# Reworked prologue: split weight load, reordered weight products, staggered loads and bias adds

A Trainium2 kernel in raw Bass, reviewed for correctness before it was run.

## The reference

~~~python
import numpy as np
import jax
import jax.numpy as jnp
def _softmax(x, axis=-1):
    return jax.nn.softmax(x, axis=axis)
def _gelu(x):
    return jax.nn.gelu(x, approximate=True)
def _silu(x):
    return jax.nn.silu(x)
def _sigmoid(x):
    return jax.nn.sigmoid(x)
def _layernorm(x, axis=-1, eps=1e-05):
    m = jnp.mean(x, axis=axis, keepdims=True)
    v = jnp.var(x, axis=axis, keepdims=True)
    return (x - m) / jnp.sqrt(v + eps)
def _scatter_add(tgt, idx, src, axis=0):
    return tgt.at[idx].add(src)
def _segment_sum(src, seg, n):
    return jax.ops.segment_sum(src, seg, n)
kernel_name = 'mk_conv_seq_d1_conv_nchw256_r2_2ba782'
def setup_inputs(seed: int=0):
    np.random.seed(seed)
    _w = jnp.asarray
    def _rec_inputs():
        import jax
        import jax.numpy as jnp
        _gk = jax.random.key(seed)
        x = -0.0002928 + 1 * jax.random.normal(jax.random.fold_in(_gk, 1), (4, 128, 32, 32), jnp.float32)
        return x
    x = _rec_inputs()
    def _L0_conv_setup():
        import jax, jax.numpy as jnp
        import numpy as np
        GN_GROUPS = 8
        GN_EPS = 1e-05
        def _group_norm(x, w, b):
            B, C, H, W = x.shape
            g = x.reshape(B, GN_GROUPS, C // GN_GROUPS, H * W)
            mean = g.mean(axis=(2, 3), keepdims=True)
            var = g.var(axis=(2, 3), keepdims=True)
            g = (g - mean) * jax.lax.rsqrt(var + GN_EPS)
            h = g.reshape(B, C, H * W)
            return h * w[None, :, None] + b[None, :, None]
        key = jax.random.key(seed)
        ks = jax.random.split(key, 11)
        B, C, H, W = (4, 128, 32, 32)
        s = 1.0 / np.sqrt(C)
        inp = {'x': jax.random.normal(ks[0], (B, C, H, W), dtype=jnp.float32), 'gn_w': jnp.ones((C,), jnp.float32), 'gn_b': jnp.zeros((C,), jnp.float32), 'qw': jax.random.normal(ks[1], (C, C), jnp.float32) * s, 'qb': jnp.zeros((C,), jnp.float32), 'kw': jax.random.normal(ks[2], (C, C), jnp.float32) * s, 'kb': jnp.zeros((C,), jnp.float32), 'vw': jax.random.normal(ks[3], (C, C), jnp.float32) * s, 'vb': jnp.zeros((C,), jnp.float32), 'pw': jax.random.normal(ks[4], (C, C), jnp.float32) * s, 'pb': jnp.zeros((C,), jnp.float32)}
        return inp
    _L0_conv_all = _L0_conv_setup()
    _L0_conv_in = {k: v for k, v in _L0_conv_all.items() if k in ('gn_w', 'gn_b', 'qw', 'qb', 'kw', 'kb', 'vw', 'vb', 'pw', 'pb')}
    del _L0_conv_all
    return {'x': x, 'L0_conv_gn_w': _L0_conv_in['gn_w'], 'L0_conv_gn_b': _L0_conv_in['gn_b'], 'L0_conv_qw': _L0_conv_in['qw'], 'L0_conv_qb': _L0_conv_in['qb'], 'L0_conv_kw': _L0_conv_in['kw'], 'L0_conv_kb': _L0_conv_in['kb'], 'L0_conv_vw': _L0_conv_in['vw'], 'L0_conv_vb': _L0_conv_in['vb'], 'L0_conv_pw': _L0_conv_in['pw'], 'L0_conv_pb': _L0_conv_in['pb']}
def reference(x, L0_conv_gn_w, L0_conv_gn_b, L0_conv_qw, L0_conv_qb, L0_conv_kw, L0_conv_kb, L0_conv_vw, L0_conv_vb, L0_conv_pw, L0_conv_pb):
    import jax
    import jax.numpy as jnp
    def _L0_conv_ref(x, gn_w, gn_b, qw, qb, kw, kb, vw, vb, pw, pb):
        import jax, jax.numpy as jnp
        import numpy as np
        GN_GROUPS = 8
        GN_EPS = 1e-05
        def _group_norm(x, w, b):
            B, C, H, W = x.shape
            g = x.reshape(B, GN_GROUPS, C // GN_GROUPS, H * W)
            mean = g.mean(axis=(2, 3), keepdims=True)
            var = g.var(axis=(2, 3), keepdims=True)
            g = (g - mean) * jax.lax.rsqrt(var + GN_EPS)
            h = g.reshape(B, C, H * W)
            return h * w[None, :, None] + b[None, :, None]
        B, C, H, W = x.shape
        h = _group_norm(x, gn_w, gn_b)
        q = jnp.einsum('oc,bcn->bon', qw, h) + qb[None, :, None]
        k = jnp.einsum('oc,bcn->bon', kw, h) + kb[None, :, None]
        v = jnp.einsum('oc,bcn->bon', vw, h) + vb[None, :, None]
        attn = jnp.einsum('bcn,bcm->bnm', q, k) / jnp.sqrt(jnp.asarray(C, x.dtype))
        attn = jax.nn.softmax(attn, axis=-1)
        out = jnp.einsum('bnm,bcm->bcn', attn, v)
        out = jnp.einsum('oc,bcn->bon', pw, out) + pb[None, :, None]
        return x + out.reshape(B, C, H, W)
    def _gn(v, G=32, eps=1e-05):
        B_, C_, H_, W_ = v.shape
        g = v.reshape(B_, G, C_ // G, H_, W_)
        m = jnp.mean(g, axis=(2, 3, 4), keepdims=True)
        s = jnp.var(g, axis=(2, 3, 4), keepdims=True)
        return ((g - m) / jnp.sqrt(s + eps)).reshape(v.shape)
    def _ln_c(v, eps=1e-06):
        m = jnp.mean(v, axis=1, keepdims=True)
        s = jnp.var(v, axis=1, keepdims=True)
        return (v - m) / jnp.sqrt(s + eps)
    def _ln_t(v, eps=1e-05):
        m = jnp.mean(v, axis=-1, keepdims=True)
        s = jnp.var(v, axis=-1, keepdims=True)
        return (v - m) / jnp.sqrt(s + eps)
    def _to_tokens(v):
        B_, C_, H_, W_ = v.shape
        return v.reshape(B_, C_, H_ * W_).transpose(0, 2, 1)
    def _from_tokens(t, like):
        B_, C_, H_, W_ = like.shape
        return t.transpose(0, 2, 1).reshape(B_, C_, H_, W_)
    x = _L0_conv_ref(x, L0_conv_gn_w, L0_conv_gn_b, L0_conv_qw, L0_conv_qb, L0_conv_kw, L0_conv_kb, L0_conv_vw, L0_conv_vb, L0_conv_pw, L0_conv_pb)
    return x
_drawn_inputs = setup_inputs
def setup_inputs(seed=0):
    import zlib
    import numpy as np
    out = dict(_drawn_inputs(seed))
    spreads = {'L0_conv_gn_w': (1.0, 0.2),
     'L0_conv_gn_b': (0.0, 0.1),
     'L0_conv_qb': (0.0, 0.734),
     'L0_conv_kb': (0.0, 0.8),
     'L0_conv_vb': (0.0, 0.1),
     'L0_conv_pb': (0.0, 0.1)}
    factors = {}
    for name, (base, spread) in spreads.items():
        noise = np.random.default_rng([zlib.crc32(name.encode()), seed]).standard_normal(out[name].shape)
        drawn = base * np.exp(spread * noise) if base else spread * noise
        out[name] = jnp.asarray(drawn.astype(out[name].dtype))
    for name, factor in factors.items():
        out[name] = (out[name] * factor).astype(out[name].dtype)
    return out
~~~

## The kernel before

This version passed the check below.

~~~python
from contextlib import ExitStack
import concourse.bass as bass
from concourse import mybir
from concourse.alu_op_type import AluOpType as ALU
F32 = mybir.dt.float32
F32R = mybir.dt.float32r
ACT = mybir.ActivationFunctionType
P = 128
Q = 32
NQ = P // Q
GROUPS = 8
EPS = 1e-5
BANK = 512
GC = 4
LAG = 7
VSPLIT = (3, 3, 2)
def build(nc, x, vectors, weights, out):
    B, C, N = x.shape
    CH = N // P
    KT = N // P
    CQ = GC * Q
    HALVES = N // BANK
    PT = KT // 2
    VP = len(VSPLIT)
    VFIRST = [sum(VSPLIT[:k]) for k in range(VP)]
    SCALE = float(C) ** -0.5
    CPG = C // GROUPS
    STEPS = B * CH
    L = B - 1
    NG = STEPS // GC
    MOVED_GROUPS = NG - 1
    DIRECT = GC * MOVED_GROUPS
    UNITS = GC * MOVED_GROUPS
    UW = 2 * CQ
    PN = 2 * P
    PW1 = P + 1
    assert B == 4 and C == P and HALVES == 2 and CH == 8 and KT == CH and sum(VSPLIT) == KT
    with ExitStack() as ctx:
        def sb(name, shape, dt=F32):
            return ctx.enter_context(nc.sbuf_tensor(name, shape, dt))
        def psum(name, shape):
            return ctx.enter_context(nc.psum_tensor(name, shape, F32))
        def sem(name):
            return ctx.enter_context(nc.semaphore(name))
        w_in = sb("w_in", [P, 4, P])
        QW, KW, PW, VW = range(4)
        cols = sb("cols", [P, 6])
        GNW, GNB, QB, KB, VB, PB = range(6)
        ident = sb("ident", [P, P])
        group_mean = sb("group_mean", [P, P])
        deviation = sb("deviation", [P, P])
        minus_half = sb("minus_half", [P, 1])
        warm = sb("warm", [P, 1])
        wa_hi = sb("wa_hi", [P, P], F32R)
        wa_lo = sb("wa_lo", [P, P], F32R)
        wpv = sb("wpv", [P, P + 3])
        g_bias = wpv[:, P + 1:P + 2]
        row_const = wpv[:, P + 2:P + 3]
        out_bias = sb("out_bias", [P, 1])
        bn = sb("bn", [P, HALVES, 6])
        chan = sb("chan", [P, 2])
        neg_mean = sb("neg_mean", [P, 1])
        cvar = sb("cvar", [P, 1])
        gvar = sb("gvar", [P, 1])
        rstd = sb("rstd", [P, 1])
        gscale = sb("gscale", [P, 1])
        gshift = sb("gshift", [P, 1])
        h = sb("h", [P, N])
        h_hi = sb("h_hi", [P, 2, N], F32R)
        h_lo = sb("h_lo", [P, 2, N], F32R)
        g_hi = sb("g_hi", [P, N], F32R)
        g_lo = sb("g_lo", [P, N], F32R)
        v = sb("v", [P, 3, KT, P])
        row_term = sb("row_term", [P, 2, CH])
        s_sb = sb("s_sb", [P, 3, N])
        rowmin = sb("rowmin", [P, CH])
        den = sb("den", [P, 2, GC])
        rden = sb("rden", [P, 2, GC])
        rden_bc = sb("rden_bc", [P, 2, BANK])
        xb = sb("xb", [P, B, N])
        pT = sb("pT", [P, 2, NQ, KT, CQ])
        blocks = [sb("blocks0", [P, NQ, KT, GC, Q]), sb("blocks1", [P, NQ, KT, GC, Q])]
        x_sb = sb("x_sb", [P, B, N])
        pair_T = sb("pair_T", [P, 2, KT, 2, P])
        S = psum("S", [P, 2, N])
        ACC = psum("ACC", [P, 2, BANK])
        A0 = psum("A0", [P, BANK])
        A1 = psum("A1", [P, BANK])
        pair_out = [ACC[:, 1, 0:PN], S[:, 1, 0:PN]]
        PROD_V, PROD_ROW, PROD_G, PROD_C, PROD_B = 0, P, P + 1, P + 2, P + 3
        product_a = S[:, 0, 0:P]
        x0_loaded = [sem(f"x0_loaded{f}") for f in range(HALVES)]
        x1_loaded, xs_loaded, w_loaded, cols_loaded = map(sem, ("x1_loaded", "xs_loaded", "w_loaded", "cols_loaded"))
        ident_ready, gm_ready, dev_ready, half_ready = map(sem, ("ident_ready", "gm_ready", "dev_ready", "half_ready"))
        prod_psum, wa_hi_ready, wa_lo_ready = map(sem, ("prod_psum", "wa_hi_ready", "wa_lo_ready"))
        wpv_ready, bias_ready = map(sem, ("wpv_ready", "bias_ready"))
        bn_ready, chan_ready, dmean_psum, neg_mean_ready = map(sem, ("bn_ready", "chan_ready", "dmean_psum", "neg_mean_ready"))
        cvar_ready, gvar_psum, gvar_ready, rstd_ready = map(sem, ("cvar_ready", "gvar_psum", "gvar_ready", "rstd_ready"))
        gscale_ready, gshift_ready = map(sem, ("gscale_ready", "gshift_ready"))
        h0_ready = [sem(f"h0_ready{f}") for f in range(HALVES)]
        h_ready, h_hi_ready, h0_lo_ready, h_lo_ready = map(sem, ("h_ready", "h_hi_ready", "h0_lo_ready", "h_lo_ready"))
        g0_hi_first, g0_lo_first = map(sem, ("g0_hi_first", "g0_lo_first"))
        g_psum, g_hi_ready, g_lo_ready = map(sem, ("g_psum", "g_hi_ready", "g_lo_ready"))
        v_psum, v_ready, row_ready = map(sem, ("v_psum", "v_ready", "row_ready"))
        xb_ready = sem("xb_ready")
        scores_psum, rowmin_ready, probs_ready, blocks_ready = map(sem, ("scores_psum", "rowmin_ready", "probs_ready", "blocks_ready"))
        moved = [[sem(f"moved{k}_{a}") for a in range(NQ)] for k in range(2)]
        MOVED = 16 * NQ
        part_done = sem("part_done")
        rden_ready, bc_psum, bc_ready = map(sem, ("rden_ready", "bc_psum", "bc_ready"))
        normed_ready, out_ready, stored = map(sem, ("normed_ready", "out_ready", "stored"))
        tp_psum, pair_done = map(sem, ("tp_psum", "pair_done"))
        pair_ready = [sem(f"pair_ready{f}") for f in range(HALVES)]
        pair_normed, pair_out_ready = map(sem, ("pair_normed", "pair_out_ready"))
        block = ctx.enter_context(nc.Block())
        @block.sync
        def _(sp):
            def move_group(g):
                sp.wait_ge(blocks_ready, GC * (g + 1))
                if g > 1:
                    sp.wait_ge(part_done, GC * (g - 1))
                for a in range(NQ):
                    for j in range(NQ):
                        sp.dma_start(pT[Q * j:Q * (j + 1), g % 2, a].rearrange("p t n -> p (t n)"),
                                     blocks[g % 2][Q * a:Q * (a + 1), j].rearrange("p t c q -> p (t c q)"))\
                          .then_inc(moved[g % 2][a], 16)
            def store_group(g):
                sp.wait_ge(out_ready, g + 1)
                b, f = g // 2, g % 2
                sp.dma_start(out[b, :, BANK * f:BANK * (f + 1)], xb[:, b, BANK * f:BANK * (f + 1)]).then_inc(stored, 16)
            for f in range(HALVES):
                cs = slice(BANK * f, BANK * (f + 1))
                sp.dma_start(x_sb[:, 0, cs], x[0, :, cs]).then_inc(x0_loaded[f], 16)
            sp.dma_start(x_sb[:, 1, :], x[1]).then_inc(x1_loaded, 16)
            sp.dma_start(x_sb[:, 2:B, :], x[2:B].rearrange("b c n -> c b n")).then_inc(xs_loaded, 16)
            for g in range(MOVED_GROUPS):
                move_group(g)
                if g > 2:
                    store_group(g - 3)
            for g in range(MOVED_GROUPS - 3, MOVED_GROUPS - 1):
                store_group(g)
            for r in range(2):
                sp.wait_ge(pair_out_ready, r + 1)
                cs = slice(BANK + PN * r, BANK + PN * (r + 1))
                sp.dma_start(out[L, :, cs], xb[:, L, cs]).then_inc(stored, 16)
                if r == 0:
                    store_group(MOVED_GROUPS - 1)
            sp.wait_ge(stored, 16 * (MOVED_GROUPS + 2))
        @block.tensor
        def _(pe):
            def group_deviations(b):
                pe.wait_ge(chan_ready, b + 1)
                if b > 1:
                    pe.wait_ge(bc_ready, 2 * b - 3)
                pe.matmul(A0[:, 0:1], deviation[:, :], chan[:, 0:1], start=True, stop=True).then_inc(dmean_psum, 1)
            def group_vars(b):
                pe.wait_ge(cvar_ready, b + 1)
                pe.wait_ge(neg_mean_ready, b + 1)
                pe.matmul(A0[:, 2:3], group_mean[:, :], cvar[:, :], start=True, stop=True).then_inc(gvar_psum, 1)
            def query_key_products():
                pe.wait_ge(w_loaded, 16)
                pe.wait_ge(cols_loaded, 16)
                pe.matmul(product_a, w_in[:, QW, :], w_in[:, KW, :], start=True, stop=True).then_inc(prod_psum, 1)
                pe.matmul(A1[:, PROD_G:PROD_G + 1], w_in[:, KW, :], cols[:, QB:QB + 1], start=True, stop=True)
                pe.matmul(A1[:, PROD_ROW:PROD_ROW + 1], w_in[:, QW, :], cols[:, KB:KB + 1], start=True, stop=True)
                pe.matmul(A1[:, PROD_C:PROD_C + 1], cols[:, QB:QB + 1].to_broadcast([P, P]), cols[:, KB:KB + 1], start=True, stop=True)
            def value_products():
                pe.matmul(A1[:, PROD_V:PROD_V + P], w_in[:, VW, :], w_in[:, PW, :], start=True, stop=True)
                pe.matmul(A1[:, PROD_B:PROD_B + 1], w_in[:, PW, :], cols[:, VB:VB + 1], start=True, stop=True).then_inc(prod_psum, 1)
            def keep_warm(n):
                for _ in range(n):
                    pe.matmul(S[:, 0, BANK:BANK + P], ident[:, :], ident[:, :], start=True, stop=True)
            def project_g(b, f):
                to = ACC[:, f, :] if b == 0 else A1[:, :]
                cs = slice(BANK * f, BANK * (f + 1))
                if b == 0:
                    pe.wait_ge(wa_hi_ready, 1)
                    pe.wait_ge(wa_lo_ready, 1)
                else:
                    pe.wait_ge(v_ready, VP * b if f == 0 else VP * b + 2)
                    pe.wait_ge(row_ready, VP * b if f == 0 else VP * b + 2)
                pe.wait_ge(h_hi_ready, HALVES * b + f + 1)
                pe.matmul(to, wa_hi[:, :], h_hi[:, b % 2, cs], start=True, stop=False)
                pe.matmul(to, wa_lo[:, :], h_hi[:, b % 2, cs], start=False, stop=False)
                if b == 0:
                    pe.wait_ge(h0_lo_ready, f + 1)
                else:
                    pe.wait_ge(h_lo_ready, b)
                pe.matmul(to, wa_hi[:, :], h_lo[:, b % 2, cs], start=False, stop=True).then_inc(g_psum, 1)
            def value_tiles(b, k):
                if b == 0 and k == 0:
                    pe.wait_ge(wpv_ready, 2)
                    pe.wait_ge(bias_ready, 1)
                    pe.wait_ge(h0_ready[0], 1)
                elif k == 0 or k == 2 and b > 0:
                    pe.wait_ge(h_ready, b)
                    pe.wait_ge(g_lo_ready, HALVES * b + 1 + k // 2)
                else:
                    if b == 0 and k == 1:
                        pe.wait_ge(h0_ready[1], 1)
                    pe.wait_ge(v_ready, VP * b + k)
                    pe.wait_ge(row_ready, VP * b + k)
                for u in range(VSPLIT[k]):
                    t = VFIRST[k] + u
                    last = pe.matmul(A1[:, PW1 * u:PW1 * (u + 1)], h[:, P * t:P * (t + 1)], wpv[:, 0:PW1], start=True, stop=True)
                last.then_inc(v_psum, 1)
            def scores(c):
                b, i = c // CH, c % CH
                if c == 0:
                    pe.wait_ge(g0_hi_first, 1)
                    pe.wait_ge(g0_lo_first, 1)
                    pe.wait_ge(wa_lo_ready, 1)
                    pe.wait_ge(h_hi_ready, HALVES)
                    pe.wait_ge(h0_lo_ready, HALVES)
                elif i == 0 or c == 1 or i == GC:
                    half = 2 if i == GC else 1
                    pe.wait_ge(g_hi_ready, HALVES * b + half)
                    pe.wait_ge(g_lo_ready, HALVES * b + half)
                if c > 1:
                    pe.wait_ge(rowmin_ready, c - 1)
                qs = slice(P * i, P * (i + 1))
                for f in range(HALVES):
                    ks = slice(BANK * f, BANK * (f + 1))
                    pe.matmul(S[:, c % 2, ks], g_hi[:, qs], h_hi[:, b % 2, ks], start=True, stop=False)
                    pe.matmul(S[:, c % 2, ks], g_hi[:, qs], h_lo[:, b % 2, ks], start=False, stop=False)
                for f in range(HALVES):
                    ks = slice(BANK * f, BANK * (f + 1))
                    last = pe.matmul(S[:, c % 2, ks], g_lo[:, qs], h_hi[:, b % 2, ks], start=False, stop=True)
                last.then_inc(scores_psum, 1)
            def broadcast_rden(g):
                pe.wait_ge(rden_ready, g + 1)
                if g < NG - 2:
                    if g > 0:
                        pe.wait_ge(bc_ready, g)
                    pe.wait_ge(gvar_ready, min(g // 2 + g % 2 + 2, B))
                    to = A0
                else:
                    pe.wait_ge(rowmin_ready, STEPS - 1)
                    to = S[:, 0, BANK * (g % 2):BANK * (g % 2 + 1)]
                for c in range(GC):
                    last = pe.transpose(to[:, P * c:P * (c + 1)], rden[:, g % 2, c:c + 1].to_broadcast([P, P]), ident[:, :])
                last.then_inc(bc_psum, 1)
            def value_part(m):
                g, u = m // GC, m % GC
                b, pair, half = g // 2, u // 2, u % 2
                if u == 0:
                    pe.wait_ge(v_ready, VP * (b + 1))
                    if g > 1:
                        pe.wait_ge(normed_ready, g - 1)
                    if g == 0:
                        pe.wait_ge(g_lo_ready, HALVES)
                if half == 0:
                    for a in (2 * pair, 2 * pair + 1):
                        pe.wait_ge(moved[g % 2][a], MOVED * (g // 2 + 1))
                to = ACC[:, g % 2, UW * pair:UW * (pair + 1)].rearrange("p (a n) -> p a n", a=2)
                for w in range(PT):
                    t = PT * half + w
                    last = pe.matmul(to, v[:, b % 3, t, :], pT[:, g % 2, 2 * pair:2 * pair + 2, t, :], start=(t == 0), stop=(t == KT - 1))
                last.then_inc(part_done, 1)
            def transpose_probs(c):
                pe.wait_ge(probs_ready, c + 1)
                for f in range(HALVES):
                    to = (A1, A0)[f]
                    if c == DIRECT and f == 0:
                        pe.wait_ge(v_ready, VP * B)
                        pe.wait_ge(row_ready, VP * B)
                    if c == DIRECT and f == 1:
                        pe.wait_ge(bc_ready, NG - 2)
                    if c > DIRECT:
                        pe.wait_ge(pair_ready[f], c - DIRECT)
                    for w in range(PT):
                        t = PT * f + w
                        last = pe.transpose(to[:, P * w:P * (w + 1)], s_sb[:, c % 3, P * t:P * (t + 1)], ident[:, :])
                    last.then_inc(tp_psum, 1)
            def value_pair(r):
                for f in range(HALVES):
                    pe.wait_ge(pair_ready[f], 2 * (r + 1))
                pe.wait_ge(normed_ready, MOVED_GROUPS - 1)
                to = pair_out[r]
                for t in range(KT):
                    last = pe.matmul(to, v[:, L % 3, t, :], pair_T[:, r, t].rearrange("p d q -> p (d q)"), start=(t == 0), stop=(t == KT - 1))
                last.then_inc(pair_done, 1)
            pe.wait_ge(ident_ready, 2)
            keep_warm(8)
            pe.wait_ge(dev_ready, 1)
            group_deviations(0)
            query_key_products()
            group_vars(0)
            value_products()
            keep_warm(6)
            project_g(0, 0)
            value_tiles(0, 0)
            for c in range(STEPS):
                b, i = c // CH, c % CH
                scores(c)
                if i == 0:
                    value_tiles(b, 1)
                    if b < L:
                        group_deviations(b + 1)
                if i == 1:
                    project_g(b, 1)
                    if b < L:
                        group_vars(b + 1)
                if i == 2:
                    value_tiles(b, 2)
                    if b > 0:
                        broadcast_rden(2 * b - 1)
                if i == 6 and b < L:
                    project_g(b + 1, 0)
                    broadcast_rden(2 * b)
                if i == 7 and b < L:
                    value_tiles(b + 1, 0)
                if c > DIRECT:
                    transpose_probs(c - 1)
                if LAG <= c < UNITS + LAG:
                    value_part(c - LAG)
            value_part(STEPS - LAG)
            transpose_probs(STEPS - 1)
            for m in range(STEPS - LAG + 1, UNITS):
                value_part(m)
            broadcast_rden(NG - 2)
            broadcast_rden(NG - 1)
            value_pair(0)
            value_pair(1)
        @block.scalar
        def _(act):
            def normalize_hi(b, f0, f1):
                act.wait_ge(gshift_ready, b + 1)
                if b > 1:
                    act.wait_ge(scores_psum, CH * (b - 1))
                cs = slice(BANK * f0, BANK * f1)
                act.activation(h_hi[:, b % 2, cs], x_sb[:, b, cs], ACT.Identity, bias=gshift[:, :], scale=gscale[:, :])\
                   .then_inc(h_hi_ready, f1 - f0)
            def normalize(b):
                act.wait_ge(v_psum, VP * b)
                act.activation(h[:, :], x_sb[:, b, :], ACT.Identity, bias=gshift[:, :], scale=gscale[:, :]).then_inc(h_ready, 1)
            def round_g(b, f):
                act.wait_ge(g_psum, HALVES * b + f + 1)
                if b > 0:
                    act.wait_ge(scores_psum, CH * (b - 1) + GC * (f + 1))
                if b == 0 and f == 0:
                    act.wait_ge(g0_lo_first, 1)
                    act.activation(g_hi[:, P:BANK], ACC[:, 0, P:BANK], ACT.Identity, bias=g_bias).then_inc(g_hi_ready, 1)
                    return
                frm = ACC[:, f, :] if b == 0 else A1[:, :]
                act.activation(g_hi[:, BANK * f:BANK * (f + 1)], frm, ACT.Identity, bias=g_bias).then_inc(g_hi_ready, 1)
            def round_first_g():
                act.wait_ge(g_psum, 1)
                act.wait_ge(wpv_ready, 1)
                act.activation(g_hi[:, 0:P], ACC[:, 0, 0:P], ACT.Identity, bias=g_bias).then_inc(g0_hi_first, 1)
            def copy_v(b, k):
                act.wait_ge(v_psum, VP * b + k + 1)
                if b > 2:
                    act.wait_ge(part_done, CH * (b - 2))
                n = VSPLIT[k]
                act.copy(v[:, b % 3, VFIRST[k]:VFIRST[k] + n, :],
                         A1[:, 0:PW1 * n].rearrange("p (t c) -> p t c", t=n)[:, :, 0:P]).then_inc(v_ready, 1)
            def exponentials(c):
                g, k = c // GC, c % GC
                act.wait_ge(rowmin_ready, c + 1)
                if g > 1 and k == 0:
                    act.wait_ge(rden_ready, g - 1)
                act.activation(s_sb[:, c % 3, :], s_sb[:, c % 3, :], ACT.Exp, bias=rowmin[:, c % CH:c % CH + 1], scale=-1.0,
                               accum_out=den[:, g % 2, k:k + 1]).then_inc(probs_ready, 1)
            def copy_rden(g):
                act.wait_ge(bc_psum, g + 1)
                if g > 1:
                    act.wait_ge(out_ready, g - 1)
                act.copy(rden_bc[:, g % 2, :], A0[:, :] if g < NG - 2 else S[:, 0, BANK * (g % 2):BANK * (g % 2 + 1)]).then_inc(bc_ready, 1)
            def copy_pair(c):
                r, d = (c - DIRECT) // 2, c % 2
                act.wait_ge(tp_psum, HALVES * (c - DIRECT) + 1)
                act.copy(pair_T[:, r, 0:PT, d, :], A1[:, :].rearrange("p (t q) -> p t q", t=PT)).then_inc(pair_ready[0], 1)
            act.dma_start(cols[:, :], vectors).then_inc(cols_loaded, 16)
            act.dma_start(w_in[:, :, :], weights.rearrange("n a b -> a n b")).then_inc(w_loaded, 16)
            act.wait_ge(half_ready, 1)
            act.activation(warm[:, :], minus_half[:, :], ACT.Exp)
            act.wait_ge(prod_psum, 1)
            act.mul(wa_hi[:, :], product_a, -SCALE).then_inc(wa_hi_ready, 1)
            act.wait_ge(prod_psum, 2)
            act.mul(wpv[:, P:P + 3], A1[:, PROD_ROW:PROD_ROW + 3], -SCALE).then_inc(wpv_ready, 1)
            act.copy(wpv[:, 0:P], A1[:, PROD_V:PROD_V + P]).then_inc(wpv_ready, 1)
            act.activation(out_bias[:, :], A1[:, PROD_B:PROD_B + 1], ACT.Identity, bias=cols[:, PB:PB + 1]).then_inc(bias_ready, 1)
            for f in range(HALVES):
                normalize_hi(0, f, f + 1)
            round_first_g()
            round_g(0, 0)
            copy_v(0, 0)
            for c in range(STEPS):
                b, i = c // CH, c % CH
                if i == 0:
                    copy_v(b, 1)
                if i == 1:
                    round_g(b, 1)
                if i == 2:
                    copy_v(b, 2)
                if i == 3 and b < L:
                    normalize_hi(b + 1, 0, HALVES)
                if i == 4 and b < L:
                    normalize(b + 1)
                if i == 5 and b > 0:
                    if b < L:
                        copy_rden(2 * b - 1)
                if i == 3 and b == L:
                    copy_rden(2 * b - 1)
                if i == 7 and b < L:
                    copy_rden(2 * b)
                if i == 6 and b < L:
                    round_g(b + 1, 0)
                if i == 7 and b < L:
                    copy_v(b + 1, 0)
                if c > DIRECT:
                    copy_pair(c - 1)
                exponentials(c)
            copy_pair(STEPS - 1)
            copy_rden(NG - 2)
            copy_rden(NG - 1)
        @block.vector
        def _(dve):
            def half_stats(b, f):
                if b == 0:
                    dve.wait_ge(x0_loaded[f], 16)
                else:
                    dve.wait_ge(x1_loaded if b == 1 else xs_loaded, 16)
                    dve.wait_ge(chan_ready, b)
                dve.bn_stats(bn[:, f, :], x_sb[:, b, BANK * f:BANK * (f + 1)]).then_inc(bn_ready, 1)
            def channel_stats(b):
                dve.wait_ge(bn_ready, HALVES * (b + 1))
                if b > 0:
                    dve.wait_ge(dmean_psum, b)
                    dve.wait_ge(cvar_ready, b)
                    dve.wait_ge(neg_mean_ready, b)
                dve.bn_aggr(chan[:, :], bn[:, :, :].rearrange("p a b -> p (a b)")).then_inc(chan_ready, 1)
            def channel_vars(b):
                dve.wait_ge(dmean_psum, b + 1)
                if b > 0:
                    dve.wait_ge(gvar_psum, b)
                    dve.wait_ge(gshift_ready, b)
                dve.scalar_tensor_tensor(cvar[:, :], A0[:, 0:1], A0[:, 0:1], chan[:, 1:2], ALU.mult, ALU.add).then_inc(cvar_ready, 1)
                dve.tensor_tensor(neg_mean[:, :], A0[:, 0:1], chan[:, 0:1], ALU.subtract).then_inc(neg_mean_ready, 1)
            def group_var(b):
                dve.wait_ge(gvar_psum, b + 1)
                if b > 0:
                    dve.wait_ge(rstd_ready, b)
                dve.tensor_scalar(gvar[:, :], A0[:, 2:3], EPS, None, ALU.add).then_inc(gvar_ready, 1)
            def shift(b):
                dve.wait_ge(gscale_ready, b + 1)
                dve.wait_ge(neg_mean_ready, b + 1)
                if b > 1:
                    dve.wait_ge(h_ready, b - 1)
                    dve.wait_ge(h_hi_ready, HALVES * b)
                if b == 1:
                    dve.wait_ge(h0_ready[1], 1)
                    dve.wait_ge(h_hi_ready, HALVES)
                dve.scalar_tensor_tensor(gshift[:, :], neg_mean[:, :], gscale[:, :], cols[:, GNB:GNB + 1], ALU.mult, ALU.add)\
                   .then_inc(gshift_ready, 1)
            def split_h0(f):
                dve.wait_ge(h0_ready[f], 1)
                dve.wait_ge(h_hi_ready, f + 1)
                cs = slice(BANK * f, BANK * (f + 1))
                dve.tensor_tensor(h_lo[:, 0, cs], h[:, cs], h_hi[:, 0, cs].bitcast(F32), ALU.subtract).then_inc(h0_lo_ready, 1)
            def split_g(b, f):
                dve.wait_ge(g_hi_ready, HALVES * b + f + 1)
                cs = slice(BANK * f, BANK * (f + 1))
                if b == 0 and f == 0:
                    dve.scalar_tensor_tensor(g_lo[:, P:BANK], ACC[:, 0, P:BANK], g_bias, g_hi[:, P:BANK].bitcast(F32), ALU.add, ALU.subtract)\
                       .then_inc(g_lo_ready, 1)
                    return
                frm = ACC[:, f, :] if b == 0 else A1[:, :]
                dve.scalar_tensor_tensor(g_lo[:, cs], frm, g_bias, g_hi[:, cs].bitcast(F32), ALU.add, ALU.subtract)\
                   .then_inc(g_lo_ready, 1)
            def split_first_g():
                dve.wait_ge(g0_hi_first, 1)
                dve.scalar_tensor_tensor(g_lo[:, 0:P], ACC[:, 0, 0:P], g_bias, g_hi[:, 0:P].bitcast(F32), ALU.add, ALU.subtract)\
                   .then_inc(g0_lo_first, 1)
            def row_terms(b, k):
                n, t0 = VSPLIT[k], VFIRST[k]
                tiles = A1[:, 0:PW1 * n].rearrange("p (t c) -> p t c", t=n)
                dve.wait_ge(v_ready, VP * b + k + 1)
                if b > 1:
                    dve.wait_ge(rowmin_ready, CH * (b - 1))
                dve.tensor_scalar(row_term[:, b % 2, t0:t0 + n], tiles[:, :, P], row_const, None, ALU.add).then_inc(row_ready, 1)
            def drain_scores(c):
                b, i = c // CH, c % CH
                dve.wait_ge(scores_psum, c + 1)
                if i in VFIRST:
                    dve.wait_ge(row_ready, VP * b + VFIRST.index(i) + 1)
                if c > 2:
                    if c - 3 < DIRECT:
                        dve.wait_ge(blocks_ready, c - 2)
                    else:
                        dve.wait_ge(tp_psum, HALVES * (c - 2 - DIRECT))
                dve.tensor_scalar(s_sb[:, c % 3, :], S[:, c % 2, :], row_term[:, b % 2, i:i + 1], None, ALU.add, ALU.min,
                                  accum_out=rowmin[:, i:i + 1]).then_inc(rowmin_ready, 1)
            def transpose_blocks(c):
                g, k = c // GC, c % GC
                dve.wait_ge(probs_ready, c + 1)
                if g > 1 and k == 0:
                    for a in range(NQ):
                        dve.wait_ge(moved[g % 2][a], MOVED * (g // 2))
                dve.transpose(blocks[g % 2][:, :, :, k, :].rearrange("p j t q -> p t j q"),
                              s_sb[:, c % 3, :].rearrange("p (t j q) -> p t j q", t=KT, j=NQ)).then_inc(blocks_ready, 1)
            def invert_denominators(g):
                dve.wait_ge(probs_ready, GC * (g + 1))
                if g > 1:
                    dve.wait_ge(bc_psum, g - 1)
                dve.reciprocal(rden[:, g % 2, :], den[:, g % 2, :]).then_inc(rden_ready, 1)
            def divide(g):
                dve.wait_ge(part_done, GC * (g + 1))
                dve.wait_ge(bc_ready, g + 1)
                by_rden = rden_bc[:, g % 2, :].rearrange("p (c a q) -> p a c q", c=GC, a=NQ)
                dve.tensor_tensor(by_rden, ACC[:, g % 2, :].rearrange("p (a c q) -> p a c q", a=NQ, c=GC), by_rden, ALU.mult)\
                   .then_inc(normed_ready, 1)
            def copy_pair(c):
                r, d = (c - DIRECT) // 2, c % 2
                dve.wait_ge(tp_psum, HALVES * (c - DIRECT) + 2)
                dve.tensor_copy(pair_T[:, r, PT:KT, d, :], A0[:, :].rearrange("p (t q) -> p t q", t=PT)).then_inc(pair_ready[1], 1)
            def finish_pair(r):
                dve.wait_ge(bc_ready, NG)
                dve.wait_ge(pair_done, r + 1)
                cs = slice(PN * r, PN * (r + 1))
                xs = xb[:, L, BANK + PN * r:BANK + PN * (r + 1)]
                dve.tensor_tensor(rden_bc[:, 1, cs], pair_out[r], rden_bc[:, 1, cs], ALU.mult).then_inc(pair_normed, 1)
                dve.wait_ge(pair_normed, r + 1)
                dve.tensor_tensor(xs, rden_bc[:, 1, cs], xs, ALU.add).then_inc(pair_out_ready, 1)
            dve.memset(minus_half[:, :], -0.5).then_inc(half_ready, 1)
            half_stats(0, 0)
            half_stats(0, 1)
            channel_stats(0)
            channel_vars(0)
            group_var(0)
            half_stats(1, 0)
            dve.wait_ge(wa_hi_ready, 1)
            dve.scalar_tensor_tensor(wa_lo[:, :], product_a, -SCALE, wa_hi[:, :].bitcast(F32), ALU.mult, ALU.subtract)\
               .then_inc(wa_lo_ready, 1)
            dve.wait_ge(cols_loaded, 16)
            shift(0)
            cs0 = slice(0, BANK)
            dve.wait_ge(gshift_ready, 1)
            dve.tensor_scalar(h[:, cs0], x_sb[:, 0, cs0], gscale[:, :], gshift[:, :], ALU.mult, ALU.add).then_inc(h0_ready[0], 1)
            split_h0(0)
            split_h0(1)
            dve.wait_ge(wpv_ready, 1)
            split_first_g()
            split_g(0, 0)
            row_terms(0, 0)
            half_stats(1, 1)
            channel_stats(1)
            for c in range(STEPS):
                b, i = c // CH, c % CH
                if i == 1 and b < L:
                    channel_vars(b + 1)
                if i == 2 and b < L:
                    group_var(b + 1)
                if i == 3 and b < L:
                    shift(b + 1)
                if c > LAG + GC - 1 and (c - LAG) % GC == 0:
                    divide((c - LAG) // GC - 1)
                drain_scores(c)
                if 0 < c <= DIRECT:
                    transpose_blocks(c - 1)
                if c % GC == 0 and c > 0:
                    invert_denominators(c // GC - 1)
                if i == 0:
                    row_terms(b, 1)
                if i == 1:
                    split_g(b, 1)
                if i == 2:
                    row_terms(b, 2)
                if i == 6 and b < L:
                    split_g(b + 1, 0)
                if i == 7 and b < L:
                    row_terms(b + 1, 0)
                if i == 7 and b < L - 1:
                    half_stats(b + 2, 0)
                    half_stats(b + 2, 1)
                    channel_stats(b + 2)
                if c > DIRECT:
                    copy_pair(c - 1)
            invert_denominators(NG - 1)
            copy_pair(STEPS - 1)
            divide(MOVED_GROUPS - 1)
            finish_pair(0)
            finish_pair(1)
        @block.gpsimd
        def _(pool):
            def group_scale(b):
                pool.wait_ge(gvar_ready, b + 1)
                if b == 1:
                    pool.wait_ge(h0_ready[0], 1)
                    pool.wait_ge(h_hi_ready, HALVES)
                if b > 1:
                    pool.wait_ge(h_ready, b - 1)
                    pool.wait_ge(h_hi_ready, HALVES * b)
                pool.tensor_tensor(rstd[:, :], gvar[:, :], minus_half[:, :], ALU.pow).then_inc(rstd_ready, 1)
                pool.wait_ge(rstd_ready, b + 1)
                pool.tensor_tensor(gscale[:, :], rstd[:, :], cols[:, GNW:GNW + 1], ALU.mult).then_inc(gscale_ready, 1)
            def split_h(b):
                pool.wait_ge(h_ready, b)
                pool.wait_ge(h_hi_ready, HALVES * (b + 1))
                if b > 1:
                    pool.wait_ge(scores_psum, CH * (b - 1))
                pool.tensor_tensor(h_lo[:, b % 2, :], h[:, :], h_hi[:, b % 2, :].bitcast(F32), ALU.subtract).then_inc(h_lo_ready, 1)
            def add_bias(b):
                if b == 0:
                    pool.wait_ge(bias_ready, 1)
                else:
                    pool.wait_ge(x1_loaded if b == 1 else xs_loaded, 16)
                pool.tensor_scalar(xb[:, b, :], x_sb[:, b, :], 1.0, out_bias[:, :], ALU.mult, ALU.add).then_inc(xb_ready, 1)
            def add_residual(g):
                b, f = g // 2, g % 2
                pool.wait_ge(normed_ready, g + 1)
                pool.wait_ge(xb_ready, b + 1)
                xs = xb[:, b, BANK * f:BANK * (f + 1)]
                pool.tensor_tensor(xs, rden_bc[:, g % 2, :], xs, ALU.add).then_inc(out_ready, 1)
            pool.memset(ident[:, :], 0.0).then_inc(ident_ready, 1)
            pool.wait_ge(ident_ready, 1)
            pool.affine_select(out=ident[:, :], in_=ident[:, :], compare_op=ALU.not_equal, fill=1.0, base=0,
                               pattern=[[-1, P]], channel_multiplier=1).then_inc(ident_ready, 1)
            gm = group_mean[:, :].rearrange("p (g c) -> p g c", g=GROUPS)
            pool.memset(group_mean[:, :], 1.0 / CPG).then_inc(gm_ready, 1)
            pool.wait_ge(gm_ready, 1)
            pool.affine_select(out=gm, in_=gm, compare_op=ALU.is_ge, fill=0.0, base=0,
                               pattern=[[-CPG, GROUPS], [0, CPG]], channel_multiplier=1).then_inc(gm_ready, 1)
            pool.wait_ge(gm_ready, 2)
            pool.affine_select(out=gm, in_=gm, compare_op=ALU.is_ge, fill=0.0, base=CPG - 1,
                               pattern=[[CPG, GROUPS], [0, CPG]], channel_multiplier=-1).then_inc(gm_ready, 1)
            pool.wait_ge(ident_ready, 2)
            pool.wait_ge(gm_ready, 3)
            pool.tensor_tensor(deviation[:, :], ident[:, :], group_mean[:, :], ALU.subtract).then_inc(dev_ready, 1)
            pool.wait_ge(half_ready, 1)
            pool.wait_ge(cols_loaded, 16)
            group_scale(0)
            pool.wait_ge(gshift_ready, 1)
            pool.tensor_scalar(h[:, BANK:N], x_sb[:, 0, BANK:N], gscale[:, :], gshift[:, :], ALU.mult, ALU.add)\
                .then_inc(h0_ready[1], 1)
            for c in range(STEPS):
                b, i = c // CH, c % CH
                if i == 2 and b < L:
                    group_scale(b + 1)
                if c == 0:
                    add_bias(0)
                    add_bias(1)
                if c == 3:
                    add_bias(2)
                    add_bias(3)
                if i == 4 and b < L:
                    split_h(b + 1)
                if c > LAG + GC - 1 and (c - LAG) % GC == 0:
                    add_residual((c - LAG) // GC - 1)
            add_residual(MOVED_GROUPS - 1)
def kernel(x, L0_conv_gn_w, L0_conv_gn_b, L0_conv_qw, L0_conv_qb, L0_conv_kw, L0_conv_kb,
           L0_conv_vw, L0_conv_vb, L0_conv_pw, L0_conv_pb):
    import numpy as np
    import concourse.bacc as bacc
    from concourse.bass_utils import run_bass_kernel_spmd
    B, C, H, W = x.shape
    given = {
        "x": np.asarray(x).reshape(B, C, H * W),
        "vectors": np.stack([L0_conv_gn_w, L0_conv_gn_b, L0_conv_qb, L0_conv_kb, L0_conv_vb, L0_conv_pb], axis=1),
        "weights": np.stack([L0_conv_qw, L0_conv_kw, np.transpose(L0_conv_pw), L0_conv_vw]),
    }
    arrays = {name: np.ascontiguousarray(a) for name, a in given.items()}
    nc = bacc.Bacc("TRN2", target_bir_lowering=False, num_devices=1)
    ins = {n: nc.dram_tensor(n, a.shape, mybir.dt.from_np(a.dtype), kind="ExternalInput").ap()
           for n, a in arrays.items()}
    out = nc.dram_tensor("out", arrays["x"].shape, F32, kind="ExternalOutput").ap()
    build(nc, **ins, out=out)
    got = run_bass_kernel_spmd(nc, [arrays], core_ids=[0])
    return got.results[0]["out"].reshape(B, C, H, W)
~~~

## The change

The change shortens the start-up of the attention kernel. The query and key weights are loaded by their own DMA, so the query-key product can start before the value and projection weights and the bias columns arrive. The x[1] load is held back until the first half of x[0] is in. Batch 1 statistics move ahead of the first g split on VectorE, the four bias adds are spread over the first steps on GpSimd, and a few extra warming matmuls fill TensorE's waits.

~~~diff
--- before.py
+++ after.py
@@ -130,8 +130,9 @@
                 sp.dma_start(out[b, :, BANK * f:BANK * (f + 1)], xb[:, b, BANK * f:BANK * (f + 1)]).then_inc(stored, 16)
             for f in range(HALVES):
                 cs = slice(BANK * f, BANK * (f + 1))
                 sp.dma_start(x_sb[:, 0, cs], x[0, :, cs]).then_inc(x0_loaded[f], 16)
+            sp.wait_ge(x0_loaded[0], 16)
             sp.dma_start(x_sb[:, 1, :], x[1]).then_inc(x1_loaded, 16)
             sp.dma_start(x_sb[:, 2:B, :], x[2:B].rearrange("b c n -> c b n")).then_inc(xs_loaded, 16)
             for g in range(MOVED_GROUPS):
                 move_group(g)
@@ -156,18 +157,20 @@
             def group_vars(b):
                 pe.wait_ge(cvar_ready, b + 1)
                 pe.wait_ge(neg_mean_ready, b + 1)
                 pe.matmul(A0[:, 2:3], group_mean[:, :], cvar[:, :], start=True, stop=True).then_inc(gvar_psum, 1)
-            def query_key_products():
+            def query_key_product():
                 pe.wait_ge(w_loaded, 16)
+                pe.matmul(product_a, w_in[:, QW, :], w_in[:, KW, :], start=True, stop=True).then_inc(prod_psum, 1)
+            def bias_products():
                 pe.wait_ge(cols_loaded, 16)
-                pe.matmul(product_a, w_in[:, QW, :], w_in[:, KW, :], start=True, stop=True).then_inc(prod_psum, 1)
+                pe.wait_ge(w_loaded, 32)
                 pe.matmul(A1[:, PROD_G:PROD_G + 1], w_in[:, KW, :], cols[:, QB:QB + 1], start=True, stop=True)
                 pe.matmul(A1[:, PROD_ROW:PROD_ROW + 1], w_in[:, QW, :], cols[:, KB:KB + 1], start=True, stop=True)
                 pe.matmul(A1[:, PROD_C:PROD_C + 1], cols[:, QB:QB + 1].to_broadcast([P, P]), cols[:, KB:KB + 1], start=True, stop=True)
-            def value_products():
-                pe.matmul(A1[:, PROD_V:PROD_V + P], w_in[:, VW, :], w_in[:, PW, :], start=True, stop=True)
-                pe.matmul(A1[:, PROD_B:PROD_B + 1], w_in[:, PW, :], cols[:, VB:VB + 1], start=True, stop=True).then_inc(prod_psum, 1)
+                pe.matmul(A1[:, PROD_B:PROD_B + 1], w_in[:, PW, :], cols[:, VB:VB + 1], start=True, stop=True)
+            def value_product():
+                pe.matmul(A1[:, PROD_V:PROD_V + P], w_in[:, VW, :], w_in[:, PW, :], start=True, stop=True).then_inc(prod_psum, 1)
             def keep_warm(n):
                 for _ in range(n):
                     pe.matmul(S[:, 0, BANK:BANK + P], ident[:, :], ident[:, :], start=True, stop=True)
             def project_g(b, f):
@@ -283,12 +286,15 @@
             pe.wait_ge(ident_ready, 2)
             keep_warm(8)
             pe.wait_ge(dev_ready, 1)
             group_deviations(0)
-            query_key_products()
+            keep_warm(1)
+            query_key_product()
             group_vars(0)
-            value_products()
-            keep_warm(6)
+            keep_warm(1)
+            bias_products()
+            value_product()
+            keep_warm(7)
             project_g(0, 0)
             value_tiles(0, 0)
             for c in range(STEPS):
                 b, i = c // CH, c % CH
@@ -371,11 +377,12 @@
                 r, d = (c - DIRECT) // 2, c % 2
                 act.wait_ge(tp_psum, HALVES * (c - DIRECT) + 1)
                 act.copy(pair_T[:, r, 0:PT, d, :], A1[:, :].rearrange("p (t q) -> p t q", t=PT)).then_inc(pair_ready[0], 1)
             act.dma_start(cols[:, :], vectors).then_inc(cols_loaded, 16)
-            act.dma_start(w_in[:, :, :], weights.rearrange("n a b -> a n b")).then_inc(w_loaded, 16)
+            act.dma_start(w_in[:, 0:2, :], weights[0:2].rearrange("n a b -> a n b")).then_inc(w_loaded, 16)
             act.wait_ge(half_ready, 1)
             act.activation(warm[:, :], minus_half[:, :], ACT.Exp)
+            act.dma_start(w_in[:, 2:4, :], weights[2:4].rearrange("n a b -> a n b")).then_inc(w_loaded, 16)
             act.wait_ge(prod_psum, 1)
             act.mul(wa_hi[:, :], product_a, -SCALE).then_inc(wa_hi_ready, 1)
             act.wait_ge(prod_psum, 2)
             act.mul(wpv[:, P:P + 3], A1[:, PROD_ROW:PROD_ROW + 3], -SCALE).then_inc(wpv_ready, 1)
@@ -539,14 +546,14 @@
             dve.wait_ge(gshift_ready, 1)
             dve.tensor_scalar(h[:, cs0], x_sb[:, 0, cs0], gscale[:, :], gshift[:, :], ALU.mult, ALU.add).then_inc(h0_ready[0], 1)
             split_h0(0)
             split_h0(1)
+            half_stats(1, 1)
+            channel_stats(1)
             dve.wait_ge(wpv_ready, 1)
             split_first_g()
             split_g(0, 0)
             row_terms(0, 0)
-            half_stats(1, 1)
-            channel_stats(1)
             for c in range(STEPS):
                 b, i = c // CH, c % CH
                 if i == 1 and b < L:
                     channel_vars(b + 1)
@@ -637,14 +644,10 @@
             for c in range(STEPS):
                 b, i = c // CH, c % CH
                 if i == 2 and b < L:
                     group_scale(b + 1)
-                if c == 0:
-                    add_bias(0)
-                    add_bias(1)
-                if c == 3:
-                    add_bias(2)
-                    add_bias(3)
+                if c in (1, 3, 6, 7):
+                    add_bias((1, 3, 6, 7).index(c))
                 if i == 4 and b < L:
                     split_h(b + 1)
                 if c > LAG + GC - 1 and (c - LAG) % GC == 0:
                     add_residual((c - LAG) // GC - 1)
~~~

## The check

The check is the build for the chip, then a run in the instruction-level simulator with its race detector on. The run must end, and the outputs must be finite and agree with the reference within bounds. The ways it can end:

A. it passes
B. a data race: two accesses to the same memory (SBUF, PSUM or DRAM) that nothing orders, a PSUM bank conflict among them
C. a semaphore race: a wait that different increments can meet, or an increment or clear that is not ordered with a wait and can change what the wait sees
D. deadlock or hang: instructions wait on each other for ever, whether the build finds the cycle, the simulator stops, or the run times out
E. NaN or inf turns up in an output or on the way
F. wrong values: finite, but they differ from the reference by more than the check allows
G. a read of memory that was never written or still holds another tile's data, or an access out of bounds
H. the build refuses the kernel: no space, an operand or instruction that the hardware rules do not allow, or a check of the builder such as low-precision accumulation
I. the chip stops the program with an error

## The review, before the run

**`w_loaded` (highest risk).** One DMA used to fill `w_in`, with one wait at 16. Now two DMAs increment the same semaphore: `w_in[:, 0:2, :]` and `w_in[:, 2:4, :]`, each `.then_inc(w_loaded, 16)`. TensorE waits for 16 in `query_key_product` and for 32 in `bias_products`.

- The wait for 32 is the full total and is sound.
- The wait for 16 is sound only if the second DMA cannot increment before that wait is met.
- Between the two issues, ScalarE runs only `act.wait_ge(half_ready, 1)` and the `warm` activation. `half_ready` comes from VectorE's first memset. Neither depends on the first weight DMA or on TensorE passing its wait, so both DMAs can be in flight together.

The Trainium skill's DMA page says a DMA's 16 is up to sixteen separate +1 writes from engines that finish independently. It warns that two in-flight DMAs on one semaphore can satisfy a wait meant for the first. Both transfers have 128 partitions outermost, so k = 16. If eight engines finish their shares of both DMAs and the other eight finish neither, the count is 8 + 8 = 16. `product_a` would then read `w_in[:, QW, :]` and `w_in[:, KW, :]` half loaded. Sharing ScalarE's queue does not order completions.

The rest of the kernel avoids this pattern:
- `x0_loaded` has one semaphore per half, and `x1_loaded` and `xs_loaded` are separate.
- `stored` is waited on only at its final total.
- `moved[k][a]` collects 4 × 16 = 64 per group, and the next group's DMAs follow the waits through `part_done` and `blocks_ready`.

**`prod_psum`.** There are still two increments, from `query_key_product` and `value_product`. The B column product now precedes V, and V carries the second increment as the last of the five A1 writes. ScalarE reads A1 only after count 2. Each product is one start/stop matmul on its own columns, so clearing written-bits loses no partial sum. Safe.

**`cols_loaded`.** `query_key_product` no longer waits for it and does not read `cols`. `bias_products` waits for it first. Safe.

**Warming matmuls.** They write `S[:, 0, BANK:BANK + P]`, a different bank from `product_a` at `S[:, 0, 0:P]`. Nobody reads that region before `scores(0)` overwrites it from the same engine. Safe.

**Sync queue.** `sp.wait_ge(x0_loaded[0], 16)` follows the issue of that load, which depends on nothing. Safe.

**VectorE order.** `half_stats(1, 1)` and `channel_stats(1)` need `x1_loaded`, `chan_ready` 1, `bn_ready` 4, `dmean_psum` 1, `cvar_ready` 1 and `neg_mean_ready` 1. All come from work that does not wait for the first g split. The overwrite of `chan` still follows its TensorE reader (`dmean_psum`) and its VectorE readers. `group_deviations(1)` still comes after `scores(0)`, hence after A0's earlier readers. No cycle and no new hazard.

**GpSimd order.** `(1, 3, 6, 7).index(c)` gives b = 0 to 3, once each, because `c` is the global step. `xb_ready` reaches 4. The first `add_residual` is at c = 11, after all four. `add_bias(0)` waits for `bias_ready`, later ones for their x loads; none waits on work behind it in the queue. `finish_pair` keeps the same ordering chain to `xb` as before.

**Shapes and numerics.** The `weights[0:2]` and `weights[2:4]` slices cover indices 0 to 3 of `w_in`. Formulas and dtypes are unchanged.

**Least trusted place:** `pe.wait_ge(w_loaded, 16)` with both weight DMAs outstanding. In simulated time TensorE probably arrives late, after x0 statistics, so values may well be correct. A detector that works from ordering should still report the semaphore. The chance of a pass rests on it treating DMAs of one queue as ordered.

A 15%, B 4%, C 77%, D 1%, E 0.5%, F 0.5%, G 1%, H 0.5%, I 0.5%.

Forecast: C.

## The result

The version failed with a semaphore race.

~~~text
SemaphoreRace: PE (I-216) waits for semaphore $104 w_loaded >= 16, which can be met by Activation (I-885) (incremented it to 16) and also by Activation (I-888) (incremented it to 32): on hardware the wait may pass after either.
~~~

## The repair

A later version passed the same check. Against the failing version:

~~~diff
--- before.py
+++ after.py
@@ -90,7 +90,7 @@
         PROD_V, PROD_ROW, PROD_G, PROD_C, PROD_B = 0, P, P + 1, P + 2, P + 3
         product_a = S[:, 0, 0:P]
         x0_loaded = [sem(f"x0_loaded{f}") for f in range(HALVES)]
-        x1_loaded, xs_loaded, w_loaded, cols_loaded = map(sem, ("x1_loaded", "xs_loaded", "w_loaded", "cols_loaded"))
+        x1_loaded, xs_loaded, w_loaded, w_vp_loaded, cols_loaded = map(sem, ("x1_loaded", "xs_loaded", "w_loaded", "w_vp_loaded", "cols_loaded"))
         ident_ready, gm_ready, dev_ready, half_ready = map(sem, ("ident_ready", "gm_ready", "dev_ready", "half_ready"))
         prod_psum, wa_hi_ready, wa_lo_ready = map(sem, ("prod_psum", "wa_hi_ready", "wa_lo_ready"))
         wpv_ready, bias_ready = map(sem, ("wpv_ready", "bias_ready"))
@@ -163,7 +163,7 @@
                 pe.matmul(product_a, w_in[:, QW, :], w_in[:, KW, :], start=True, stop=True).then_inc(prod_psum, 1)
             def bias_products():
                 pe.wait_ge(cols_loaded, 16)
-                pe.wait_ge(w_loaded, 32)
+                pe.wait_ge(w_vp_loaded, 16)
                 pe.matmul(A1[:, PROD_G:PROD_G + 1], w_in[:, KW, :], cols[:, QB:QB + 1], start=True, stop=True)
                 pe.matmul(A1[:, PROD_ROW:PROD_ROW + 1], w_in[:, QW, :], cols[:, KB:KB + 1], start=True, stop=True)
                 pe.matmul(A1[:, PROD_C:PROD_C + 1], cols[:, QB:QB + 1].to_broadcast([P, P]), cols[:, KB:KB + 1], start=True, stop=True)
@@ -381,7 +381,7 @@
             act.dma_start(w_in[:, 0:2, :], weights[0:2].rearrange("n a b -> a n b")).then_inc(w_loaded, 16)
             act.wait_ge(half_ready, 1)
             act.activation(warm[:, :], minus_half[:, :], ACT.Exp)
-            act.dma_start(w_in[:, 2:4, :], weights[2:4].rearrange("n a b -> a n b")).then_inc(w_loaded, 16)
+            act.dma_start(w_in[:, 2:4, :], weights[2:4].rearrange("n a b -> a n b")).then_inc(w_vp_loaded, 16)
             act.wait_ge(prod_psum, 1)
             act.mul(wa_hi[:, :], product_a, -SCALE).then_inc(wa_hi_ready, 1)
             act.wait_ge(prod_psum, 2)
~~~

## Which parts matter

Each of these was run through the same check:

- only the part of the repair at lines 93 to 93 (from `x1_loaded, xs_loaded, w_loaded, cols_loaded = map(sem, ("x1_loaded", "`) of the failing version: failed with a semaphore race, as before
- the repair without its part at lines 166 to 166 (from `pe.wait_ge(w_loaded, 32)`) of the failing version: deadlocked ("DeadlockException: Deadlock detected! / simulate(): machine quiescent with 47 timeline(s) still parked — deadlock: /   core 0 I-1093: parked on SemWait { wait: SyncWait { sync_type: semaphore, id: 129, ant_name: Some("h_hi_ready"), wait_mode: sem_ge_imm, wait_value: Some(1), wait_reg: None }, receive_overhead_ns: 7 }")
- the repair without its part at lines 384 to 384 (from `act.dma_start(w_in[:, 2:4, :], weights[2:4].rearrange("n a b -> a n b"`) of the failing version: failed with a semaphore race, as before

## Why

The fault is two DMAs counting on one semaphore, with a wait placed at the first one's total. ScalarE issues `act.dma_start(w_in[:, 0:2, :], ...).then_inc(w_loaded, 16)`. After `act.wait_ge(half_ready, 1)` and the `warm` activation, it issues `act.dma_start(w_in[:, 2:4, :], ...).then_inc(w_loaded, 16)`. TensorE's `query_key_product` does `pe.wait_ge(w_loaded, 16)` and then reads `w_in[:, QW, :]` and `w_in[:, KW, :]`, which only the first DMA fills.

Nothing on ScalarE between the two issues depends on TensorE having passed that wait, or on the first DMA having landed. `half_ready` comes from VectorE's first memset. The second increment is therefore free to arrive while the wait is still open.

The message says this: PE (I-216) waits for `w_loaded >= 16`, "which can be met by Activation (I-885) (incremented it to 16) and also by Activation (I-888) (incremented it to 32)". The code has one wait on `w_loaded` at 16 and two increments of it, so I-885 and I-888 must be the two weight DMAs. The wait at 32 in `bias_products` names the full total and is not the one reported. The version before the change had a single weight DMA, so 16 could only mean that all of it had landed.

The repair gives the second DMA its own semaphore, `w_vp_loaded`.

- The line that removes the race is `.then_inc(w_vp_loaded, 16)` on the second DMA. Without it the run fails with the same race.
- The new name in the `map(sem, ...)` line only declares the semaphore. Alone, it fails as before. Leaving it out while keeping the other two parts was not run.
- `pe.wait_ge(w_vp_loaded, 16)` in `bias_products` must go with the moved increment. With the old wait kept, `w_loaded` stops at 16 and 32 never comes.

The deadlock of that partial run follows from code order. On TensorE, `bias_products` comes before `value_product`, which makes the second `prod_psum` increment. On ScalarE, `act.wait_ge(prod_psum, 2)` comes before `normalize_hi(0, ...)`, which increments `h_hi_ready`. TensorE is held at 32, so ScalarE is held at `prod_psum` 2. Whoever waits for `h_hi_ready` 1 is then held too, which is the parked wait printed. VectorE's `split_h0(0)` has such a wait and can reach it. The printed lines do not name the engine.

This is a cure and does not merely silence the check. `w_loaded` now has one source, so 16 means the query and key weights are complete. `bias_products` also reads the `QW` and `KW` slices, and it is covered because `query_key_product` waits for them earlier in the same TensorE queue.

The other parts of the change have nothing to do with the failure: the wait before the x[1] load, the reordered products and warming matmuls, the moved batch 1 statistics, and the spread bias adds. All of them remain in the version that passed.

The evidence does not settle whether the wait ever actually passed early in the simulated run. It also does not settle whether holding the second DMA until after ScalarE's `act.wait_ge(prod_psum, 1)` would satisfy the check (not run).

## On a chip

It could do harm on a chip: the Trainium skill's page on DMA bandwidth and descriptors says the 16 is counted by engines that finish independently, and that two DMAs in flight on one semaphore can satisfy a wait before the first has fully landed. `product_a` would then be computed from partly loaded weights, and the scores would be wrong with no error raised. No hardware run is shown, and TensorE first waits for `chan_ready`, so the early pass may be rare.

## The review in hindsight

The review was right and named the wait that the tool reported. The deciding step was asking what could stop the second weight DMA from incrementing before the wait at 16 was met. It listed the two ScalarE instructions between the issues and found that "Neither depends on the first weight DMA or on TensorE passing its wait".

It also separated the sound wait at the full total of 32 from the unsound one at 16. It refused to take ScalarE's shared queue as an order of completion.

Its remaining doubt was that a pass would rest on the checker "treating DMAs of one queue as ordered". The message answers that: both increments are by Activation, and the wait is still refused.

The places it closed as safe (`prod_psum`, the VectorE order, the GpSimd bias adds) are unchanged in the version that passed.

## What to carry to other kernels

When one load is split into two so that a consumer can start early, give each part its own semaphore. A wait at 16 on a semaphore that two in-flight DMAs increment does not say that either one has fully landed, even when one engine issues both. Where a semaphore is shared, check each wait on it: whether it stands at the full total of the increments that can be in flight, and if not, what keeps the later DMA from being issued before that wait has passed or the earlier DMA has landed. When an increment moves to a new semaphore, recheck every wait whose total included it, and what still orders its reads after the increments that stayed: here the wait left at 32 turned the race into a deadlock.
